# Attention phase: softmax row reciprocals moved from GpSimd to the Vector engine, with the rotary step queued behind the next group's score maxima

A Trainium2 kernel in raw Bass, reviewed for correctness before it was run.

## The reference

~~~python
import numpy as np
import jax
import jax.numpy as jnp
def _softmax(x, axis=-1):
    return jax.nn.softmax(x, axis=axis)
def _gelu(x):
    return jax.nn.gelu(x, approximate=True)
def _silu(x):
    return jax.nn.silu(x)
def _sigmoid(x):
    return jax.nn.sigmoid(x)
def _layernorm(x, axis=-1, eps=1e-05):
    m = jnp.mean(x, axis=axis, keepdims=True)
    v = jnp.var(x, axis=axis, keepdims=True)
    return (x - m) / jnp.sqrt(v + eps)
def _scatter_add(tgt, idx, src, axis=0):
    return tgt.at[idx].add(src)
def _segment_sum(src, seg, n):
    return jax.ops.segment_sum(src, seg, n)
kernel_name = 'mk_xattn_ffn_d1_seqx_r2_a51e40'
def setup_inputs(seed: int=0):
    np.random.seed(seed)
    _w = jnp.asarray
    def _rec_inputs():
        import jax
        import jax.numpy as jnp
        _rk = jax.random.key(seed)
        x = 7.22e-05 + 1 * jax.random.normal(jax.random.fold_in(_rk, 1), (16, 256, 512), jnp.float32)
        _lenS = 256 - jax.random.randint(jax.random.fold_in(_rk, 7), (16,), 0, max(1, 256 // 4) + 1, jnp.int32)
        _lenS2 = 256 - jax.random.randint(jax.random.fold_in(_rk, 8), (16,), 0, max(1, 256 // 4) + 1, jnp.int32)
        _ctx_1024P = jax.random.normal(jax.random.fold_in(_rk, 11), (16, 16, 512), jnp.float32)
        _ctx_1024c = jax.random.dirichlet(jax.random.fold_in(_rk, 511), 0.3 * jnp.ones((16,), jnp.float32), (16, 256))
        _ctx_1024t = jnp.einsum('bsk,bkd->bsd', _ctx_1024c, _ctx_1024P)
        _ctx_1024t = _ctx_1024t * jax.lax.rsqrt(jnp.mean(jnp.square(_ctx_1024t)) + 1e-12) * 0.953939
        ctx_1024 = 4.13588e-05 + 0.999923 * (_ctx_1024t + 0.3 * jax.random.normal(jax.random.fold_in(_rk, 611), (16, 256, 512), jnp.float32))
        return (x, ctx_1024)
    x, ctx_1024 = _rec_inputs()
    def _L0_xattn_setup():
        import jax, jax.numpy as jnp
        import numpy as np
        import math
        B, S, D, H = (4, 1024, 512, 16)
        HD = D // H
        def _rope_tables(seq_len, dim, base=10000.0):
            half = dim // 2
            inv_freq = 1.0 / base ** (jnp.arange(half, dtype=jnp.float32) / half)
            angles = jnp.arange(seq_len, dtype=jnp.float32)[:, None] * inv_freq[None, :]
            return (jnp.cos(angles), jnp.sin(angles))
        def _apply_rope(x, cos, sin):
            half = x.shape[-1] // 2
            x1, x2 = (x[..., :half], x[..., half:])
            c = cos[None, None, :, :]
            s = sin[None, None, :, :]
            return jnp.concatenate([x1 * c - x2 * s, x1 * s + x2 * c], axis=-1)
        key = jax.random.key(seed)
        ks = jax.random.split(key, 7)
        sc = 1.0 / math.sqrt(D)
        return {'Q': jax.random.normal(ks[0], (B, S, D), jnp.float32), 'K': jax.random.normal(ks[1], (B, S, D), jnp.float32), 'V': jax.random.normal(ks[2], (B, S, D), jnp.float32), 'Wq': jax.random.normal(ks[3], (D, D), jnp.float32) * sc, 'bq': jnp.zeros((D,), jnp.float32), 'Wk': jax.random.normal(ks[4], (D, D), jnp.float32) * sc, 'bk': jnp.zeros((D,), jnp.float32), 'Wv': jax.random.normal(ks[5], (D, D), jnp.float32) * sc, 'bv': jnp.zeros((D,), jnp.float32), 'Wo': jax.random.normal(ks[6], (D, D), jnp.float32) * sc, 'bo': jnp.zeros((D,), jnp.float32)}
    _L0_xattn_all = _L0_xattn_setup()
    _L0_xattn_in = {k: v for k, v in _L0_xattn_all.items() if k in ('Wq', 'bq', 'Wk', 'bk', 'Wv', 'bv', 'Wo', 'bo')}
    del _L0_xattn_all
    def _L0_ffn_setup():
        import jax, jax.numpy as jnp
        import numpy as np
        BLOCK = 32
        W_BITS = 4
        ACT_BITS = 16
        def act_qdq(x):
            qmax = 2.0 ** (ACT_BITS - 1) - 1.0
            scale = jnp.maximum(jnp.max(jnp.abs(x)) / qmax, 1e-12)
            return jnp.clip(jnp.round(x / scale), -qmax - 1.0, qmax) * scale
        def fixed_qdq_u16(x):
            scale = 1.0 / 65536.0
            return jnp.clip(jnp.round(x / scale), 0.0, 65535.0) * scale
        def lpbq_dequant(w):
            O, I = w.shape
            qmax = 2.0 ** (W_BITS - 1) - 1.0
            wb = w.reshape(O, I // BLOCK, BLOCK)
            s = jnp.maximum(jnp.max(jnp.abs(wb), axis=-1, keepdims=True) / qmax, 1e-12)
            wq = jnp.clip(jnp.round(wb / s), -qmax - 1.0, qmax) * s
            return wq.reshape(O, I)
        key = jax.random.key(seed)
        k1, k2, k3, k4 = jax.random.split(key, 4)
        B, S, H, I = (2, 2048, 512, 1536)
        x = jax.random.normal(k1, (B, S, H), jnp.float32)
        w_gate = jax.random.normal(k2, (I, H), jnp.float32) * 0.02
        w_up = jax.random.normal(k3, (I, H), jnp.float32) * 0.02
        w_down = jax.random.normal(k4, (H, I), jnp.float32) * 0.02
        return {'x': x, 'w_gate': w_gate, 'w_up': w_up, 'w_down': w_down}
    _L0_ffn_all = _L0_ffn_setup()
    _L0_ffn_in = {k: v for k, v in _L0_ffn_all.items() if k in ('w_gate', 'w_up', 'w_down')}
    del _L0_ffn_all
    return {'x': x, 'ctx_1024': ctx_1024, 'L0_xattn_Wq': _L0_xattn_in['Wq'], 'L0_xattn_bq': _L0_xattn_in['bq'], 'L0_xattn_Wk': _L0_xattn_in['Wk'], 'L0_xattn_bk': _L0_xattn_in['bk'], 'L0_xattn_Wv': _L0_xattn_in['Wv'], 'L0_xattn_bv': _L0_xattn_in['bv'], 'L0_xattn_Wo': _L0_xattn_in['Wo'], 'L0_xattn_bo': _L0_xattn_in['bo'], 'L0_ffn_w_gate': _L0_ffn_in['w_gate'], 'L0_ffn_w_up': _L0_ffn_in['w_up'], 'L0_ffn_w_down': _L0_ffn_in['w_down']}
def reference(x, ctx_1024, L0_xattn_Wq, L0_xattn_bq, L0_xattn_Wk, L0_xattn_bk, L0_xattn_Wv, L0_xattn_bv, L0_xattn_Wo, L0_xattn_bo, L0_ffn_w_gate, L0_ffn_w_up, L0_ffn_w_down):
    import jax
    import jax.numpy as jnp
    def _L0_xattn_ref(Q, K, V, Wq, bq, Wk, bk, Wv, bv, Wo, bo):
        import jax, jax.numpy as jnp
        import numpy as np
        import math
        B, S, D, H = (4, 1024, 512, 16)
        HD = D // H
        def _rope_tables(seq_len, dim, base=10000.0):
            half = dim // 2
            inv_freq = 1.0 / base ** (jnp.arange(half, dtype=jnp.float32) / half)
            angles = jnp.arange(seq_len, dtype=jnp.float32)[:, None] * inv_freq[None, :]
            return (jnp.cos(angles), jnp.sin(angles))
        def _apply_rope(x, cos, sin):
            half = x.shape[-1] // 2
            x1, x2 = (x[..., :half], x[..., half:])
            c = cos[None, None, :, :]
            s = sin[None, None, :, :]
            return jnp.concatenate([x1 * c - x2 * s, x1 * s + x2 * c], axis=-1)
        bs, n, _ = Q.shape
        q = (Q @ Wq.T + bq).reshape(bs, n, H, HD).transpose(0, 2, 1, 3)
        k = (K @ Wk.T + bk).reshape(bs, n, H, HD).transpose(0, 2, 1, 3)
        v = (V @ Wv.T + bv).reshape(bs, n, H, HD).transpose(0, 2, 1, 3)
        cos, sin = _rope_tables(n, HD)
        q = _apply_rope(q, cos, sin)
        k = _apply_rope(k, cos, sin)
        scores = jnp.einsum('bhqd,bhkd->bhqk', q, k) / math.sqrt(HD)
        causal = jnp.tril(jnp.ones((n, n), dtype=bool))
        scores = jnp.where(causal[None, None], scores, -jnp.inf)
        probs = jax.nn.softmax(scores, axis=-1)
        out = jnp.einsum('bhqk,bhkd->bhqd', probs, v)
        out = out.transpose(0, 2, 1, 3).reshape(bs, n, D)
        return out @ Wo.T + bo
    def _L0_ffn_ref(x, w_gate, w_up, w_down):
        import jax, jax.numpy as jnp
        import numpy as np
        BLOCK = 32
        W_BITS = 4
        ACT_BITS = 16
        def act_qdq(x):
            qmax = 2.0 ** (ACT_BITS - 1) - 1.0
            scale = jnp.maximum(jnp.max(jnp.abs(x)) / qmax, 1e-12)
            return jnp.clip(jnp.round(x / scale), -qmax - 1.0, qmax) * scale
        def fixed_qdq_u16(x):
            scale = 1.0 / 65536.0
            return jnp.clip(jnp.round(x / scale), 0.0, 65535.0) * scale
        def lpbq_dequant(w):
            O, I = w.shape
            qmax = 2.0 ** (W_BITS - 1) - 1.0
            wb = w.reshape(O, I // BLOCK, BLOCK)
            s = jnp.maximum(jnp.max(jnp.abs(wb), axis=-1, keepdims=True) / qmax, 1e-12)
            wq = jnp.clip(jnp.round(wb / s), -qmax - 1.0, qmax) * s
            return wq.reshape(O, I)
        x = act_qdq(x)
        up = act_qdq(x @ lpbq_dequant(w_up).T)
        gate = act_qdq(x @ lpbq_dequant(w_gate).T)
        sig = fixed_qdq_u16(jax.nn.sigmoid(gate))
        gate = act_qdq(gate * sig)
        o = act_qdq(gate * up)
        return o @ lpbq_dequant(w_down).T
    x = x + _L0_xattn_ref(_layernorm(x, axis=-1), ctx_1024, ctx_1024, L0_xattn_Wq, L0_xattn_bq, L0_xattn_Wk, L0_xattn_bk, L0_xattn_Wv, L0_xattn_bv, L0_xattn_Wo, L0_xattn_bo)
    x = x + _L0_ffn_ref(_layernorm(x, axis=-1), L0_ffn_w_gate, L0_ffn_w_up, L0_ffn_w_down)
    return x
_drawn_inputs = setup_inputs
def setup_inputs(seed=0):
    import zlib
    import numpy as np
    out = dict(_drawn_inputs(seed))
    spreads = {'L0_xattn_bq': (0.0, 0.433),
     'L0_xattn_bk': (0.0, 0.8),
     'L0_xattn_bv': (0.0, 0.1),
     'L0_xattn_bo': (0.0, 0.1)}
    factors = {}
    for name, (base, spread) in spreads.items():
        noise = np.random.default_rng([zlib.crc32(name.encode()), seed]).standard_normal(out[name].shape)
        drawn = base * np.exp(spread * noise) if base else spread * noise
        out[name] = jnp.asarray(drawn.astype(out[name].dtype))
    for name, factor in factors.items():
        out[name] = (out[name] * factor).astype(out[name].dtype)
    return out
~~~

## The kernel before

This version passed the check below.

Parts that the change does not touch are left out, as marked.

~~~python
from contextlib import ExitStack, contextmanager
import concourse.bass as bass
from concourse import mybir
ALU = mybir.AluOpType
ACT = mybir.ActivationFunctionType
AX = mybir.AxisListType
F32 = mybir.dt.float32
F16 = mybir.dt.float16
BF16 = mybir.dt.bfloat16
I32 = mybir.dt.int32
I16 = mybir.dt.int16
U16 = mybir.dt.uint16
REDUCE = bass.bass_isa.ReduceOp
P = 128
BATCH, SEQ, D = 16, 256, 512
HEADS, HD = 16, 32
INNER = 1536
DC = D // P
TT = SEQ // P
IC = INNER // P
HG = P // HD
GROUPS = HEADS // HG
QBLOCK = 32
LN_EPS = 1e-5
STEP_FLOOR = 1e-12
TINY = 1e-30
EXPONENT = 0x7F800000
MAGIC = 1.5 * 2.0 ** 23
SCORE_SCALE = float(HD) ** -0.5
MASKED = -1e30
WMAX = 7.0
QMAX = 32767.0
SIG = 65536.0
HALF_TURN = [(k + HD // 2) % HD for k in range(HD)]
MATS = ("q", "k", "v", "o", "gate", "up", "down", "ctx")
MQ, MK, MV, MO, MG, MU, MD, MC = range(8)
class Tally:
    def __init__(self, start=0, by=1):
        self.value, self.by, self.made = start, by, 0
    def next(self):
        self.made += 1
        self.value = self.value + self.by
        return self.value
class Ring:
    def __init__(self, banks):
        self.banks, self.at = banks, 0
        self.fills = [Tally() for _ in range(banks)]
    def next(self):
        b = self.at % self.banks
        self.at += 1
        return b, self.fills[b].next()
@contextmanager
def loop(eng, lo, hi, tallies):
    start = [t.value for t, _ in tallies]
    with eng.Fori(lo, hi) as i:
        for (t, n), v in zip(tallies, start):
            t.value, t.made = v + (i - lo) * (t.by * n), 0
        yield i
        for k, (t, n) in enumerate(tallies):
            assert t.made == n, ("tally", k, "made", t.made, "said", n)
    for (t, n), v in zip(tallies, start):
        t.value = v + t.by * n * (hi - lo)
def row(view, i):
    if isinstance(i, int):
        return view[i]
    v = view[bass.ds(i, 1)]
    names = "abcd"[: len(v.shape) - 2]
    return v.rearrange(f"z p {' '.join(names)} -> (z p) {' '.join(names)}")
def split_scales(dve, link, dst_inv, dst_half, peak, power):
    link(dve.tensor_scalar(peak, peak, TINY, None, ALU.max))
# ... lines 71 to 73 left out
def prepare(nc, io, keep):
    CH, RB = 4, 4
    n_ffn, n_ctx = 3 * IC // CH, BATCH * TT // CH
    n_peak = 4 + n_ffn + n_ctx
    with ExitStack() as ctx:
        def buf(name, shape, dt):
            return ctx.enter_context(nc.sbuf_tensor(name, shape, dt))
        def sem(name):
            return ctx.enter_context(nc.semaphore(name))
# ... lines 83 to 97 left out
        banks = ctx.enter_context(nc.psum_tensor("prep_banks", [P, 4, D], F32))
        bias_bank = ctx.enter_context(nc.psum_tensor("bias_bank", [P, D], F32))
# ... lines 100 to 124 left out
        def _(sp):
            for k in range(4):
                sp.dma_start(raw_attn[:, k * CH:(k + 1) * CH, :], attn_loads[k]).then_inc(attn_in[k], 16)
            for name in ("cos", "sin", "bqk", "bv", "bias_row"):
                sp.dma_start(keep[name][:, :], io[name]).then_inc(const_in, 16)
            for k in range(n_ffn + n_ctx):
                if k >= RB:
                    sp.wait_ge(peak_done, 4 + k - RB + 1)
                src = ffn_loads[k] if k < n_ffn else ctx_loads[:, (k - n_ffn) * CH:(k - n_ffn + 1) * CH, :]
                sp.dma_start(raw[:, k % RB, :, :], src).then_inc(raw_in[k % RB], 16)
            quantised = Tally()
            lo = Tally(4 * DC)
# ... lines 137 to 140 left out
                for b in range(2):
                    sp.wait_ge(w_quantised, quantised.next())
                    sp.dma_start(w_raw[:, b, :], row(io["ffn_w"], i * 2 + (2 + b))).then_inc(w_in[b], 16)
                for b in range(2):
                    sp.wait_ge(lo_ready, lo.next())
                    sp.dma_start(row(stores, i * 2 + b), parts[:, b]).then_inc(parts_stored[b], 16)
            for b in range(2):
                sp.wait_ge(lo_ready, lo.next())
                sp.dma_start(row(stores, units - 2 + b), parts[:, b]).then_inc(parts_stored[b], 16)
            for b in range(2):
                sp.wait_ge(parts_stored[b], 16 * (units // 2) + 16)
        @block.gpsimd
        def _(pool):
            pool.memset(keep["ident"][:, :], 0.0).then_inc(pool_step, 1)
            pool.memset(keep["ident_b"][:, :], 0.0).then_inc(pool_step, 1)
            pool.memset(keep["mask"][:, :], 0.0).then_inc(pool_step, 1)
            pool.memset(keep["minus_half"][:, :], -0.5).then_inc(pool_step, 1)
            pool.memset(ones[:, :], 1.0).then_inc(pool_step, 1)
            pool.memset(keep["minus_one"][:, :], -1.0).then_inc(pool_step, 1)
            pool.wait_ge(pool_step, 6)
            for name in ("ident", "ident_b"):
                pool.affine_select(out=keep[name][:, :], in_=keep[name][:, :], compare_op=ALU.not_equal, fill=1.0,
                                   base=0, pattern=[[-1, P]], channel_multiplier=1).then_inc(ident_ready, 1)
            for at in (0, P):
                diag = keep["mask"][:, at:at + P]
                pool.affine_select(out=diag, in_=diag, compare_op=ALU.is_ge, fill=MASKED,
                                   base=0, pattern=[[-1, P]], channel_multiplier=1).then_inc(ident_ready, 1)
            pool.wait_ge(peaks_joined, 1)
            pool.partition_all_reduce(top8[:, :], peak8[:, :], P, REDUCE.max).then_inc(top_ready, 1)
        @block.vector
        def _(dve):
            done = Tally()
            def link(ins):
                ins.then_inc(dve_step, 1)
                dve.wait_ge(dve_step, done.next())
            fills = [0] * RB
            for k in range(n_peak):
                if k < 4:
                    dve.wait_ge(attn_in[k], 16)
                    src = raw_attn[:, k * CH:(k + 1) * CH, :]
                else:
                    b = (k - 4) % RB
                    fills[b] += 16
                    dve.wait_ge(raw_in[b], fills[b])
                    src = raw[:, b, :, :]
                dve.tensor_reduce(peak[:, k:k + 1], src, AX.XY, ALU.max, apply_absolute_value=True).then_inc(peak_done, 1)
            dve.wait_ge(peak_done, n_peak)
            dve.tensor_copy(peak8[:, 0:4], peak[:, 0:4]).then_inc(dve_step, 1)
            done.next()
            per = IC // CH
            dve.tensor_reduce(peak8[:, 4:7], peak[:, 4:4 + 3 * per].rearrange("p (m k) -> p m k", k=per), AX.X,
                              ALU.max).then_inc(dve_step, 1)
            done.next()
            link(dve.tensor_reduce(peak8[:, 7:8], peak[:, 4 + 3 * per:n_peak], AX.X, ALU.max))
# ... lines 195 to 274 left out
        def _(act):
# ... lines 276 to 278 left out
            for u in range(4 * DC):
# ... lines 280 to 282 left out
                if m == MO:
                    act.activation(wo32[:, :, r * P:(r + 1) * P], src, ACT.Copy).then_inc(wo_ready, 1)
                act.activation(keep["attn_hi"][:, m, :, r * P:(r + 1) * P], src, ACT.Copy,
                               scale=keep["inv"][:, m:m + 1]).then_inc(hi_ready, 1)
# ... lines 287 to 338 left out
def attend(nc, io, keep):
    RING = 4
    FILLS = 4 * GROUPS + TT + 2 * TT + TT + GROUPS + TT
    with ExitStack() as ctx:
        def buf(name, shape, dt):
            return ctx.enter_context(nc.sbuf_tensor(name, shape, dt))
        def sem(name):
            return ctx.enter_context(nc.semaphore(name))
# ... lines 347 to 380 left out
        score_banks = ctx.enter_context(nc.psum_tensor("score_banks", [P, HG, D], F32))
        banks = ctx.enter_context(nc.psum_tensor("ring_banks", [P, RING, D], F32))
# ... lines 383 to 400 left out
        def _(sp):
            def turn(i, steps, par):
# ... lines 403 to 415 left out
                if "out" in names:
                    sp.wait_ge(x2_ready, TT * i)
                    sp.dma_start(row(x2_tiles, i - 1), x2[:, :, :]).then_inc(x2_stored, 16)
                    b, n = ring_job(steps)
                    sp.wait_ge(emptied[b], n + 1)
                    sp.dma_start(row(io["xt2"], i - 1), xt2[:, :, :]).then_inc(xt2_stored, 16)
                else:
                    ring_job(steps)
            ring = Ring(RING)
            def ring_job(steps):
                count = {"turn_p": 3, "apply": 1, "value": TT, "turn": 2 * TT, "out": TT, "query_key": 1, "turn_x2": TT}
                mine = None
                for s, _ in steps:
                    for _ in range(count.get(s, 0)):
                        last = ring.next()
                    if s == "turn_x2":
                        mine = last
                return mine
            turns(sp, turn, [(f, FILLS, RING) for f in ring.fills])
            sp.wait_ge(x2_stored, 16 * BATCH)
            sp.wait_ge(xt2_stored, 16 * BATCH)
        @block.gpsimd
        def _(pool):
            def turn(i, steps, par):
                for s, g in steps:
                    if s == "norm":
                        pool.wait_ge(var_ready, i + 3)
                        pool.tensor_tensor(rstd[:, :], var_eps[:, :], keep["minus_half"][:, :],
                                           ALU.pow).then_inc(rstd_ready, 1)
                    if s == "out":
                        pool.wait_ge(var2_ready, i)
                        pool.tensor_tensor(rstd2[:, :], var_eps2[:, :], keep["minus_half"][:, :],
                                           ALU.pow).then_inc(rstd2_ready, 1)
                    if s == "residual":
                        pool.wait_ge(res_loaded, i * 16 + 16)
                        if not isinstance(i, int) or i > 0:
                            pool.wait_ge(x2_ready, i * TT)
                        pool.tensor_tensor(xb[:, :, :], x_res[:, :, :],
                                           keep["bias_row"][:, :].unsqueeze(1).to_broadcast([P, TT, D]),
                                           ALU.add).then_inc(xb_ready, 1)
                    if s == "scores":
                        pool.wait_ge(exped, i * GROUPS + (g + 1))
                        pool.tensor_tensor(per_sum[:, g % 2], row_sum[:, g % 2],
                                           keep["minus_one"][:, :].rearrange("p (q h) -> p q h", q=2),
                                           ALU.pow).then_inc(sums_ready, 1)
                        pool.wait_ge(sums_ready, i * GROUPS + (g + 1))
                        pr, ps = prob[:, g % 2], per_sum[:, g % 2]
                        pool.tensor_tensor(pr[:, :, 0:P], pr[:, :, 0:P],
                                           ps[:, 0, :].unsqueeze(2).to_broadcast([P, HG, P]), ALU.mult)
                        pool.tensor_tensor(pr[:, :, P:3 * P], pr[:, :, P:3 * P],
                                           ps[:, 1, :].unsqueeze(2).to_broadcast([P, HG, 2 * P]),
                                           ALU.mult).then_inc(normed, 1)
            turns(pool, turn, [])
        @block.vector
        def _(dve):
            ring = Ring(RING)
            done = Tally()
            def link(ins):
                ins.then_inc(dve_step, 1)
                dve.wait_ge(dve_step, done.next())
            def mean_and_var(st, mean, var_eps):
                dve.tensor_tensor(mean[:, :], st[:, :, 1], st[:, :, 4], ALU.add).then_inc(dve_step, 1)
                done.next()
                dve.tensor_tensor(half_gap[:, :], st[:, :, 1], st[:, :, 4], ALU.subtract).then_inc(dve_step, 1)
                done.next()
                link(dve.tensor_tensor(spread[:, :], st[:, :, 2], st[:, :, 5], ALU.add))
                dve.tensor_scalar(mean[:, :], mean[:, :], 0.5, None, ALU.mult).then_inc(dve_step, 1)
                done.next()
                link(dve.tensor_scalar(half_gap[:, :], half_gap[:, :], 0.5, None, ALU.mult))
                dve.tensor_scalar(spread[:, :], spread[:, :], 1.0 / D, LN_EPS, ALU.mult, ALU.add).then_inc(dve_step, 1)
                done.next()
                link(dve.tensor_tensor(half_gap[:, :], half_gap[:, :], half_gap[:, :], ALU.mult))
                return dve.tensor_tensor(var_eps[:, :], spread[:, :], half_gap[:, :], ALU.add)
            def turn(i, steps, par):
                for s, g in steps:
                    if s == "norm":
                        dve.wait_ge(x_loaded, i * 16 + 48)
                        for t in range(TT):
                            ins = dve.bn_stats(stats[:, t, :], x_in[:, t, :])
                            if t == TT - 1:
                                link(ins)
                        mean_and_var(stats, mean, var_eps).then_inc(var_ready, 1)
                        dve.wait_ge(rstd_ready, i + 3)
                        for t in range(TT):
                            last = dve.tensor_scalar(xn[:, t, :], x_in[:, t, :], mean[:, t:t + 1], rstd[:, t:t + 1],
                                                     ALU.subtract, ALU.mult)
                        last.then_inc(xn_ready, 1)
                    if s == "turn":
                        for k in range(2 * TT):
                            b, n = ring.next()
                            dve.wait_ge(turn_hi, i * (2 * TT) + (2 * TT + k + 1))
                            t = k % TT
                            src = banks[:, b, :].rearrange("p (c o) -> p c o", c=DC)
                            if k < TT:
                                dve.tensor_tensor(xt[:, 1, :, t * P:(t + 1) * P], src, xt[:, 0, :, t * P:(t + 1) * P],
                                                  ALU.subtract).then_inc(emptied[b], 1)
                            else:
                                dve.scalar_tensor_tensor(
                                    out=ct[:, 1, :, t * P:(t + 1) * P], in0=src, scalar=keep["inv"][:, MC:MC + 1],
                                    in1=ct[:, 0, :, t * P:(t + 1) * P], op0=ALU.mult,
                                    op1=ALU.subtract).then_inc(emptied[b], 1)
                    if s == "value":
                        for _ in range(TT):
                            ring.next()
                    if s == "query_key":
                        b, n = ring.next()
                        src = raw[:, g % 2]
                        sin = keep["sin"][:, :].unsqueeze(1).to_broadcast([P, 2, SEQ])
                        cos = keep["cos"][:, :].unsqueeze(1).to_broadcast([P, 2, SEQ])
                        dve.wait_ge(emptied[b], n + 1)
                        link(dve.tensor_tensor(by_sin[:, :, :], src, sin, ALU.mult))
                        dve.tensor_tensor(by_cos[:, :, :], src, cos, ALU.mult).then_inc(raw_used, 1)
                        dve.stream_shuffle(sin_turned[:, :, :].rearrange("p a t -> p (a t)"),
                                           by_sin[:, :, :].rearrange("p a t -> p (a t)"), HALF_TURN).then_inc(dve_step, 1)
                        dve.wait_ge(dve_step, done.next())
                        dve.tensor_tensor(qk[:, g], by_cos[:, :, :], sin_turned[:, :, :], ALU.add).then_inc(rotated, 1)
                    if s == "scores":
                        dve.wait_ge(scored, i * GROUPS + (g + 1))
                        dve.tensor_reduce(neg_max[:, 0, :], score_banks[:, :, 0:P], AX.X, ALU.max,
                                          negate=True).then_inc(dve_step, 1)
                        done.next()
                        link(dve.tensor_reduce(neg_max[:, 1, :], score_banks[:, :, P:3 * P], AX.X, ALU.max, negate=True))
                        dve.tensor_scalar(neg_max[:, :, :], neg_max[:, :, :], SCORE_SCALE, None,
                                          ALU.mult).then_inc(max_ready, 1)
                    if s == "turn_p":
                        ring.next(), ring.next()
                        b, n = ring.next()
                        dve.wait_ge(filled[b], n)
                        dve.tensor_copy(pt1[:, :, :], banks[:, b, :].rearrange("p (h q) -> p h q", h=HG)).then_inc(emptied[b], 1)
                    if s == "apply":
                        ib = i - 1 if g == GROUPS - 1 else i
                        b, n = ring.next()
                        dve.wait_ge(heads_hi, ib * GROUPS + (g + 1))
                        dve.tensor_tensor(ot[:, 1, g, :], banks[:, b, 0:SEQ], ot[:, 0, g, :],
                                          ALU.subtract).then_inc(emptied[b], 1)
                    if s == "out":
                        if not isinstance(i, int) or i > 1:
                            dve.wait_ge(x2_stored, i * 16 - 16)
                        dve.wait_ge(xb_ready, i)
                        for t in range(TT):
                            b, n = ring.next()
                            dve.wait_ge(filled[b], n)
                            dve.scalar_tensor_tensor(out=x2[:, t, :], in0=banks[:, b, :], scalar=keep["back"][:, 2:3],
                                                     in1=xb[:, t, :], op0=ALU.mult, op1=ALU.add).then_inc(emptied[b], 1)
                            dve.wait_ge(emptied[b], n + 1)
                            dve.bn_stats(stats2[:, t, :], x2[:, t, :]).then_inc(x2_ready, 1)
                        dve.wait_ge(x2_ready, i * TT)
# ... lines 563 to 577 left out
        def _(act):
# ... lines 579 to 582 left out
            def exps(i, g):
                act.wait_ge(max_ready, i * GROUPS + (g + 1))
                for h in range(HG):
                    for part, (lo, hi) in enumerate(((0, P), (P, 3 * P))):
                        last = act.activation(prob[:, g % 2, h, lo:hi], score_banks[:, h, lo:hi], ACT.Exp,
                                              bias=neg_max[:, part, h:h + 1], scale=SCORE_SCALE,
                                              accum_out=row_sum[:, g % 2, part, h:h + 1])
                last.then_inc(exped, 1)
            def turn(i, steps, par):
                pending = None
                for s, g in steps:
# ... lines 594 to 596 left out
                    if s == "turn":
                        for k in range(2 * TT):
# ... lines 599 to 602 left out
                            if k < TT:
                                act.activation(xt[:, 0, :, t * P:(t + 1) * P], src, ACT.Copy).then_inc(turn_hi, 1)
                            else:
                                act.activation(ct[:, 0, :, t * P:(t + 1) * P], src, ACT.Copy,
                                               scale=keep["inv"][:, MC:MC + 1]).then_inc(turn_hi, 1)
                    if s == "value":
                        for t in range(TT):
                            b, n = ring.next()
                            act.wait_ge(filled[b], n)
                            act.activation(v[:, par, t, :], banks[:, b, :], ACT.Copy).then_inc(emptied[b], 1)
                    if s == "query_key":
                        b, n = ring.next()
                        act.wait_ge(filled[b], n)
                        act.wait_ge(raw_used, i * GROUPS + (GROUPS + g + 1))
                        act.activation(raw[:, g % 2, 0, :], banks[:, b, 0:SEQ], ACT.Identity,
                                       bias=keep["bqk"][:, g:g + 1], scale=keep["back"][:, 0:1])
                        act.activation(raw[:, g % 2, 1, :], banks[:, b, SEQ:2 * SEQ], ACT.Identity,
                                       bias=keep["bqk"][:, DC + g:DC + g + 1],
                                       scale=keep["back"][:, 1:2]).then_inc(emptied[b], 1)
                    if s == "scores":
                        pending = (i, g)
                    if s == "turn_p":
                        for half in range(2):
                            b, n = ring.next()
                            act.wait_ge(filled[b], n)
                            act.activation(pt0[:, 2 * half:2 * half + 2, :],
                                           banks[:, b, :].rearrange("p (h q) -> p h q", h=2),
                                           ACT.Copy).then_inc(emptied[b], 1)
                        ring.next()
                        if pending is not None:
# ... lines 633 to 641 left out
                    if s == "turn_x2":
                        if not isinstance(i, int) or i > 1:
                            act.wait_ge(xt2_stored, i * 16 - 16)
                        for t in range(TT):
                            b, n = ring.next()
                            act.wait_ge(filled[b], n)
                            act.activation(xt2[:, :, t * P:(t + 1) * P],
                                           banks[:, b, :].rearrange("p (c o) -> p c o", c=DC),
                                           ACT.Copy).then_inc(emptied[b], 1)
                if pending is not None:
                    exps(*pending)
            turns(act, turn, [(f, FILLS, RING) for f in ring.fills])
        @block.tensor
        def _(pe):
            ring = Ring(RING)
            attn_hi, attn_lo, ident = keep["attn_hi"], keep["attn_lo"], keep["ident"]
            def fill():
                b, n = ring.next()
                pe.wait_ge(emptied[b], n)
                return b, n
            def three(out, pairs):
# ... lines 663 to 669 left out
            def turn(i, steps, par):
                for s, g in steps:
# ... lines 672 to 692 left out
                    if s == "query_key":
                        if g == 0:
                            pe.wait_ge(emptied[turned[0]], turned[1])
                        b, n = fill()
                        cols = slice(g * P, (g + 1) * P)
# ... lines 698 to 702 left out
                    if s == "scores":
                        pe.wait_ge(rotated, i * GROUPS + (g + 1))
                        if g > 0 or not isinstance(i, int) or i > 0:
                            pe.wait_ge(exped, i * GROUPS + g)
                        for h in range(HG):
                            f = slice(h * HD, (h + 1) * HD)
# ... lines 709 to 717 left out
                    if s == "turn_p":
                        ib = i - 1 if g == GROUPS - 1 else i
                        pe.wait_ge(normed, ib * GROUPS + (g + 1))
                        outs = []
                        for half in range(2):
# ... lines 723 to 734 left out
                    if s == "apply":
                        vp = v[:, 1 - par if g == GROUPS - 1 else par]
                        b, n = fill()
                        for k, n_out in outs:
                            pe.wait_ge(emptied[k], n_out)
                        for h in range(HG):
                            cols = slice((g * HG + h) * HD, (g * HG + h + 1) * HD)
# ... lines 742 to 749 left out
                    if s == "out":
                        pe.wait_ge(emptied[heads_out[0]], heads_out[1])
                        for t in range(TT):
                            b, n = fill()
# ... lines 754 to 765 left out
N = 512
TOK = BATCH * SEQ
NG = TOK // N
W2 = 2 * N
PIECES = TOK // W2
def hold(eng, sem, value, held):
    eng.wait_ge(sem, value)
    eng.sem_inc(held, 1)
class Scales:
# ... lines 775 to 786 left out
def project(nc, io, keep, sc, xq, qg, phase):
    up = phase == "up"
    turns_of_2 = IC // 2
    with ExitStack() as ctx:
        def buf(name, shape, dt):
            return ctx.enter_context(nc.sbuf_tensor(f"{phase}_{name}", shape, dt))
        def sem(name):
            return ctx.enter_context(nc.semaphore(f"{phase}_{name}"))
        ST, CB = 2, 4
# ... lines 796 to 805 left out
        banks = ctx.enter_context(nc.psum_tensor(f"{phase}_banks", [P, 4, 2, N], F32))
# ... lines 807 to 823 left out
        def _(sp):
# ... lines 825 to 840 left out
            def weights(i, b):
                sp.wait_ge(filled, fills.value)
                sp.dma_start(w[:, b], row(w_units, i * 2 + (2 + b))).then_inc(w_in[b], 16)
            acts = Tally()
# ... lines 845 to 882 left out
        def _(pe):
            weights_in = [Tally(by=16), Tally(by=16)]
            emptied = Tally(-4)
            def turn(i, first):
                for a in range(2):
                    pe.wait_ge(w_in[a], weights_in[a].next())
                    for j in range(PIECES):
# ... lines 890 to 893 left out
                        else:
                            pe.wait_ge(staged, emptied.next())
                        for half in range(2):
                            n = 2 * j + half
# ... lines 898 to 910 left out
        def _(act):
# ... lines 912 to 918 left out
            def evacuate(j):
                act.wait_ge(filled, fills.next())
                act.wait_ge(peaked, free.next())
                act.wait_ge(stored[j % ST], store[j % ST].next())
                act.activation(stage[:, j % ST, :], banks[:, j].rearrange("p h n -> p (h n)"), ACT.Copy,
                               scale=back).then_inc(staged, 1)
            per_turn = [(fills, 2 * PIECES), (free, 2 * PIECES)] + [(t, 2 * PIECES // ST) for t in store]
            if not up:
# ... lines 927 to 979 left out
        def _(dve):
            done = Tally()
            def link(ins):
                ins.then_inc(dve_step, 1)
                dve.wait_ge(dve_step, done.next())
            pieces = Tally()
            if not up:
# ... lines 987 to 1013 left out
            def join():
                for _ in range(2 * PIECES):
                    all_peaks.next()
                dve.wait_ge(peaked, all_peaks.value)
                link(dve.tensor_tensor(run_peak[:, :], run_peak[:, :], peaks[:, :], ALU.max))
            per_turn = [(pieces, 2 * PIECES), (all_peaks, 2 * PIECES)]
# ... lines 1020 to 1032 left out
            with loop(dve, 0, third, per_turn + [(done, 2 * n_chain + 2), (sigs, n_chain), (acts, n_chain)]) as i:
                c = 0
                for a in range(2):
                    for j in range(PIECES):
                        peak_of(a, j)
                        for _ in range(2):
# ... lines 1039 to 1045 left out
                            c += 1
                dve.wait_ge(act_done, acts.value)
                link(dve.tensor_tensor(act_run[:, :], act_run[:, :], act_peaks[:, :], ALU.max))
                join()
# ... lines 1050 to 1055 left out
            with loop(dve, 0, third, per_turn + [(done, n_chain + 1), (sigs, n_chain), (written, n_chain)]) as i:
                c = 0
                for a in range(2):
                    for j in range(PIECES):
                        peak_of(a, j)
                        for _ in range(2):
                            b = c % CB
                            dve.wait_ge(act_done, written.value)
                            dve.wait_ge(sig_ready, sigs.next())
                            link(dve.tensor_scalar(sig_steps[:, :], chain[:, b, :], SIG, SIG - 1.0, ALU.mult, ALU.min))
# ... lines 1066 to 1070 left out
def find_product_peak(nc, io, keep, sc, qg):
    CB = 4
    with ExitStack() as ctx:
        def buf(name, shape, dt):
            return ctx.enter_context(nc.sbuf_tensor("peak_" + name, shape, dt))
        def sem(name):
            return ctx.enter_context(nc.semaphore("peak_" + name))
# ... lines 1078 to 1123 left out
        def _(dve):
            done = Tally()
            def link(ins):
                ins.then_inc(dve_step, 1)
                dve.wait_ge(dve_step, done.next())
            link(dve.tensor_reduce(run_peak[:, 0:1], run_peak[:, :], AX.X, ALU.max))
            dve.tensor_copy(run_peak[:, 1:2], run_peak[:, 0:1]).then_inc(joined, 1)
# ... lines 1131 to 1135 left out
            with loop(dve, 0, IC, [(done, PIECES // 2 + 1), (ready, PIECES)]) as m:
                for j in range(PIECES):
                    dve.wait_ge(steps_ready, ready.next())
                    dve.wait_ge(steps_used, ready.value)
                    if j % 2 == 0:
                        dve.sem_inc(held, 1)
# ... lines 1142 to 1146 left out
                    else:
                        dve.tensor_tensor_reduce(out=product[:, 0, :], in0=a_size[:, :], in1=u_steps[:, 0, :], scale=1.0,
                                                 scalar=0.0, op0=ALU.mult, op1=ALU.max,
                                                 accum_out=peaks[:, j:j + 1]).then_inc(steps_used, 1)
                dve.wait_ge(steps_used, ready.value + 2)
                link(dve.tensor_tensor(run_peak[:, 0:PIECES], run_peak[:, 0:PIECES], peaks[:, :], ALU.max))
            link(dve.tensor_reduce(run_peak[:, 0:1], run_peak[:, 0:PIECES], AX.X, ALU.max))
# ... lines 1154 to 1158 left out
def project_down(nc, io, keep, sc, qg):
    PR = IC // 2
    UB = 3
    TG = N // P
    with ExitStack() as ctx:
        def buf(name, shape, dt):
            return ctx.enter_context(nc.sbuf_tensor("down_" + name, shape, dt))
        def sem(name):
            return ctx.enter_context(nc.semaphore("down_" + name))
# ... lines 1168 to 1173 left out
        banks = ctx.enter_context(nc.psum_tensor("down_banks", [P, TG, D], F32))
# ... lines 1175 to 1259 left out
        def _(dve):
# ... lines 1261 to 1263 left out
            def link(ins):
                ins.then_inc(dve_step, 1)
                dve.wait_ge(dve_step, done.next())
            def multiply(n, q, first):
                dve.wait_ge(u_ready, us.next())
# ... lines 1269 to 1274 left out
            def parts(par, q, free):
# ... lines 1276 to 1279 left out
                dve.tensor_tensor(oq[:, par, 1, 2 * q:2 * q + 2, :], o_steps[:, q % 2], oq[:, par, 0, 2 * q:2 * q + 2, :],
                                  ALU.subtract).then_inc(split, 1)
            def add(t):
                dve.wait_ge(filled, fills.next())
                dve.wait_ge(x2_loaded[t], x2s[t].next())
                dve.scalar_tensor_tensor(out=y[:, t, :], in0=banks[:, t, :], scalar=sc["d_back"], in1=y[:, t, :],
                                         op0=ALU.mult, op1=ALU.add).then_inc(summed, 1)
            def group(n, par, first, before, before2, free):
                for q in range(PR):
# ... lines 1289 to 1306 left out
        def _(pe):
            ready, sums = Tally(), Tally(-TG)
            def group(par, first):
                for _ in range(PR):
                    ready.next()
                for t in range(TG):
                    if t == 0:
                        pe.wait_ge(split, ready.value)
                    if first:
                        sums.next()
# ... lines 1317 to 1331 left out
def feed_forward(nc, io, keep):
    with ExitStack() as ctx:
        def buf(name, shape, dt):
            return ctx.enter_context(nc.sbuf_tensor(name, shape, dt))
# ... lines 1336 to 1338 left out
        keep["w_down_in"] = ctx.enter_context(nc.semaphore("w_down_in"))
        qg = buf("qg", [P, IC * TOK], I16)
        with ExitStack() as wide:
            xq = wide.enter_context(nc.sbuf_tensor("xq", [P, 2, NG, DC, N], F16))
# ... lines 1343 to 1347 left out
def build(nc, io):
    def scratch(name, shape, dt):
        return nc.dram_tensor(name + "_dram", shape, dt, kind="Internal").ap()
    io["w_parts"] = scratch("w_parts", (3 * IC, P, 2, DC, P), F16)
    io["x2"] = scratch("x2", (BATCH, SEQ, D), F32)
    io["xt2"] = scratch("xt2", (BATCH, P, DC, SEQ), F32)
    io["gates"] = scratch("gates", (IC, P, TOK), F32)
    io["ups"] = scratch("ups", (IC, P, TOK), F32)
    with ExitStack() as ctx:
        keep = {
            "half": ctx.enter_context(nc.sbuf_tensor("half", [P, 8], F32)),
            "x2_peak": ctx.enter_context(nc.sbuf_tensor("x2_peak", [P, 1], F32)),
        }
        with ExitStack() as first:
            def buf(name, shape, dt):
                keep[name] = first.enter_context(nc.sbuf_tensor(name, shape, dt))
            buf("ident", [P, P], F32)
            buf("ident_b", [P, P], BF16)
            buf("mask", [P, 2 * P], BF16)
            buf("minus_half", [P, TT], F32)
            buf("minus_one", [P, 2 * HG], F32)
            buf("inv", [P, 8], F32)
            buf("back", [P, 3], F32)
            buf("cos", [P, SEQ], F32)
            buf("sin", [P, SEQ], F32)
            buf("bqk", [P, 2 * DC], F32)
            buf("bv", [P, DC], F32)
            buf("bias_row", [P, D], F32)
            buf("attn_hi", [P, 4, DC, D], F16)
            buf("attn_lo", [P, 4, DC, D], F16)
            prepare(nc, io, keep)
            attend(nc, io, keep)
        feed_forward(nc, io, keep)
def kernel(x, ctx_1024, L0_xattn_Wq, L0_xattn_bq, L0_xattn_Wk, L0_xattn_bk, L0_xattn_Wv, L0_xattn_bv,
           L0_xattn_Wo, L0_xattn_bo, L0_ffn_w_gate, L0_ffn_w_up, L0_ffn_w_down):
    import numpy as np
    import concourse.bacc as bacc
    from concourse.bass_utils import run_bass_kernel_spmd as run
    half = HD // 2
    freq = (1.0 / 10000.0 ** (np.arange(half, dtype=np.float32) / np.float32(half))).astype(np.float32)
    angle = (np.arange(SEQ, dtype=np.float32)[None, :] * freq[:, None]).astype(np.float32)
    cos, sin = np.cos(angle), np.sin(angle)
    heads = P // HD
    units = lambda w: np.asarray(w).reshape(-1, P, D)
    arrays = {
# ... lines 1393 to 1401 left out
        "cos": np.tile(np.concatenate([cos, cos]), (heads, 1)),
        "sin": np.tile(np.concatenate([sin, -sin]), (heads, 1)),
# ... lines 1404 to 1406 left out
    io = {k: nc.dram_tensor(f"in_{k}", v.shape, F32, kind="ExternalInput").ap() for k, v in arrays.items()}
    io["out"] = nc.dram_tensor("out_y", (BATCH, SEQ, D), F32, kind="ExternalOutput").ap()
# ... lines 1409 to 1412 left out
~~~

## The change

The softmax row sums are now inverted by `dve.reciprocal` on the Vector engine instead of a GpSimd `pow`, so the `minus_one` constant goes away and GpSimd only does the two normalising multiplies. The rotary work for a query/key group is collected in a `late` list and issued after the next group's score maxima and probability copy, so those critical steps no longer wait behind it. The last group's rotation crosses into the next turn. There `Ring.back(2)` recovers the bank and fill number of its projection.

~~~diff
--- before.py
+++ after.py
@@ -48,8 +48,11 @@
     def next(self):
         b = self.at % self.banks
         self.at += 1
         return b, self.fills[b].next()
+    def back(self, k):
+        b = (self.at - k) % self.banks
+        return b, self.fills[b].value
 @contextmanager
 def loop(eng, lo, hi, tallies):
     start = [t.value for t, _ in tallies]
     with eng.Fori(lo, hi) as i:
@@ -155,10 +158,9 @@
             pool.memset(keep["ident_b"][:, :], 0.0).then_inc(pool_step, 1)
             pool.memset(keep["mask"][:, :], 0.0).then_inc(pool_step, 1)
             pool.memset(keep["minus_half"][:, :], -0.5).then_inc(pool_step, 1)
             pool.memset(ones[:, :], 1.0).then_inc(pool_step, 1)
-            pool.memset(keep["minus_one"][:, :], -1.0).then_inc(pool_step, 1)
-            pool.wait_ge(pool_step, 6)
+            pool.wait_ge(pool_step, 5)
             for name in ("ident", "ident_b"):
                 pool.affine_select(out=keep[name][:, :], in_=keep[name][:, :], compare_op=ALU.not_equal, fill=1.0,
                                    base=0, pattern=[[-1, P]], channel_multiplier=1).then_inc(ident_ready, 1)
             for at in (0, P):
@@ -453,12 +455,8 @@
                         pool.tensor_tensor(xb[:, :, :], x_res[:, :, :],
                                            keep["bias_row"][:, :].unsqueeze(1).to_broadcast([P, TT, D]),
                                            ALU.add).then_inc(xb_ready, 1)
                     if s == "scores":
-                        pool.wait_ge(exped, i * GROUPS + (g + 1))
-                        pool.tensor_tensor(per_sum[:, g % 2], row_sum[:, g % 2],
-                                           keep["minus_one"][:, :].rearrange("p (q h) -> p q h", q=2),
-                                           ALU.pow).then_inc(sums_ready, 1)
                         pool.wait_ge(sums_ready, i * GROUPS + (g + 1))
                         pr, ps = prob[:, g % 2], per_sum[:, g % 2]
                         pool.tensor_tensor(pr[:, :, 0:P], pr[:, :, 0:P],
                                            ps[:, 0, :].unsqueeze(2).to_broadcast([P, HG, P]), ALU.mult)
@@ -485,10 +483,33 @@
                 dve.tensor_scalar(spread[:, :], spread[:, :], 1.0 / D, LN_EPS, ALU.mult, ALU.add).then_inc(dve_step, 1)
                 done.next()
                 link(dve.tensor_tensor(half_gap[:, :], half_gap[:, :], half_gap[:, :], ALU.mult))
                 return dve.tensor_tensor(var_eps[:, :], spread[:, :], half_gap[:, :], ALU.add)
+            def per_row_sum(i, g):
+                dve.wait_ge(exped, i * GROUPS + (g + 1))
+                dve.reciprocal(per_sum[:, g % 2], row_sum[:, g % 2]).then_inc(sums_ready, 1)
+            def rotate(g, b, n):
+                src = raw[:, g % 2]
+                sin = keep["sin"][:, :].unsqueeze(1).to_broadcast([P, 2, SEQ])
+                cos = keep["cos"][:, :].unsqueeze(1).to_broadcast([P, 2, SEQ])
+                dve.wait_ge(emptied[b], n + 1)
+                link(dve.tensor_tensor(by_sin[:, :, :], src, sin, ALU.mult))
+                dve.tensor_tensor(by_cos[:, :, :], src, cos, ALU.mult).then_inc(raw_used, 1)
+                dve.stream_shuffle(sin_turned[:, :, :].rearrange("p a t -> p (a t)"),
+                                   by_sin[:, :, :].rearrange("p a t -> p (a t)"), HALF_TURN).then_inc(dve_step, 1)
+                dve.wait_ge(dve_step, done.next())
+                dve.tensor_tensor(qk[:, g], by_cos[:, :, :], sin_turned[:, :, :], ALU.add).then_inc(rotated, 1)
             def turn(i, steps, par):
+                names = [s for s, _ in steps]
+                late = []
+                if "scores" in names and "out" in names:
+                    late.append((rotate, (GROUPS - 1, *ring.back(2))))
+                waiting = False
                 for s, g in steps:
+                    if waiting and s != "turn_p":
+                        for f, args in late:
+                            f(*args)
+                        late, waiting = [], False
                     if s == "norm":
                         dve.wait_ge(x_loaded, i * 16 + 48)
                         for t in range(TT):
                             ins = dve.bn_stats(stats[:, t, :], x_in[:, t, :])
@@ -518,26 +539,22 @@
                         for _ in range(TT):
                             ring.next()
                     if s == "query_key":
                         b, n = ring.next()
-                        src = raw[:, g % 2]
-                        sin = keep["sin"][:, :].unsqueeze(1).to_broadcast([P, 2, SEQ])
-                        cos = keep["cos"][:, :].unsqueeze(1).to_broadcast([P, 2, SEQ])
-                        dve.wait_ge(emptied[b], n + 1)
-                        link(dve.tensor_tensor(by_sin[:, :, :], src, sin, ALU.mult))
-                        dve.tensor_tensor(by_cos[:, :, :], src, cos, ALU.mult).then_inc(raw_used, 1)
-                        dve.stream_shuffle(sin_turned[:, :, :].rearrange("p a t -> p (a t)"),
-                                           by_sin[:, :, :].rearrange("p a t -> p (a t)"), HALF_TURN).then_inc(dve_step, 1)
-                        dve.wait_ge(dve_step, done.next())
-                        dve.tensor_tensor(qk[:, g], by_cos[:, :, :], sin_turned[:, :, :], ALU.add).then_inc(rotated, 1)
+                        if "scores" in names:
+                            late.append((rotate, (g, b, n)))
+                        else:
+                            rotate(g, b, n)
                     if s == "scores":
                         dve.wait_ge(scored, i * GROUPS + (g + 1))
                         dve.tensor_reduce(neg_max[:, 0, :], score_banks[:, :, 0:P], AX.X, ALU.max,
                                           negate=True).then_inc(dve_step, 1)
                         done.next()
                         link(dve.tensor_reduce(neg_max[:, 1, :], score_banks[:, :, P:3 * P], AX.X, ALU.max, negate=True))
                         dve.tensor_scalar(neg_max[:, :, :], neg_max[:, :, :], SCORE_SCALE, None,
                                           ALU.mult).then_inc(max_ready, 1)
+                        late.append((per_row_sum, (i, g)))
+                        waiting = True
                     if s == "turn_p":
                         ring.next(), ring.next()
                         b, n = ring.next()
                         dve.wait_ge(filled[b], n)
@@ -1364,9 +1381,8 @@
             buf("ident", [P, P], F32)
             buf("ident_b", [P, P], BF16)
             buf("mask", [P, 2 * P], BF16)
             buf("minus_half", [P, TT], F32)
-            buf("minus_one", [P, 2 * HG], F32)
             buf("inv", [P, 8], F32)
             buf("back", [P, 3], F32)
             buf("cos", [P, SEQ], F32)
             buf("sin", [P, SEQ], F32)
~~~

## The check

The check is the build for the chip, then a run in the instruction-level simulator with its race detector on. The run must end, and the outputs must be finite and agree with the reference within bounds. The ways it can end:

A. it passes
B. a data race: two accesses to the same memory (SBUF, PSUM or DRAM) that nothing orders, a PSUM bank conflict among them
C. a semaphore race: a wait that different increments can meet, or an increment or clear that is not ordered with a wait and can change what the wait sees
D. deadlock or hang: instructions wait on each other for ever, whether the build finds the cycle, the simulator stops, or the run times out
E. NaN or inf turns up in an output or on the way
F. wrong values: finite, but they differ from the reference by more than the check allows
G. a read of memory that was never written or still holds another tile's data, or an access out of bounds
H. the build refuses the kernel: no space, an operand or instruction that the hardware rules do not allow, or a check of the builder such as low-precision accumulation
I. the chip stops the program with an error

## The review, before the run

The schedule builder `turns` is not shown. The visible counts imply that turn i handles scores of batch i, `query_key` of batch i+1, and group 3's `turn_p`/`apply` of batch i-1. Slot g then reads `scores g`, `turn_p g-1`, `query_key g`, `apply g-1`.

**Carried rotation (least trusted).** `late` is local, so the `rotate` queued by `query_key 3` is dropped at turn end and must be rebuilt by `late.append((rotate, (GROUPS - 1, *ring.back(2))))`.
- This is right only if exactly one fill follows `query_key 3`. `apply 2` is that fill under the implied order.
- `back` reads the bank's last tally value. With k=2 of 4 banks, that is the fill's own n.
- In the loop, two turns make 2·30 = 60 fills, 15 per bank. The bank index repeats and the symbolic value is set before the body begins.
- Turn -1 has no scores, so it rotates at once. Turn 0 lacks `out` and needs no carry. Turns 1 to 15 each carry one, and turn 16 has no scores.
- Turn 0 runs three rotations, each steady turn 1+3, and turn 15 the last one. With turn -1's four, that makes 64. A steady turn still makes 8 `done` steps for rotation, so the loop's count assertion holds.

**Lost reciprocal at turn end.** There is no final flush. `per_row_sum(i,3)` is issued at the first step that is not `turn_p` after `scores 3`. `apply 2` belongs to the same turn (`ib = i` for g=2), so the flush happens, in turn 15 too.

**`raw[:, g % 2]`.** ACT writes it and DVE reads it after `dve.wait_ge(emptied[b], n + 1)`. By then the bank may have been refilled (query_key p, apply p+1, `turn_p` p+2..p+4) and DVE may have issued the next increment. PE refilled only after ACT's increment, so the increments are ordered and the older threshold still means ACT's write. Reuse is held by `raw_used`: fill F waits for F+1, which with two priming counts needs rotation F-2. That rotation was issued a slot earlier.

**`qk[:, g]`.** Rotation g runs after DVE has seen `scored` for a later group, so PE has finished the old scores g. Scores 3 of batch i waits for 4i+4 in `rotated`. The carried rotation supplies it in slot 0 of the same turn.

**`row_sum`.** DVE waits `exped` for 4i+g+1. ACT overwrites the slot at g+2 only after `max_ready` of g+2, which DVE issues after the reciprocal.

**`per_sum`.** DVE writes slot g%2. GpSimd's reads for g-2 end with `normed`, PE's `turn_p g-2` waits for that, and DVE has waited for its `filled`. The overwrite is ordered.

**`prob`.** GpSimd dropped its own `exped` wait, but `sums_ready` follows DVE's `exped` wait, so ACT's writes are covered transitively.

**Deadlock.** In slot g, DVE publishes `max_ready` before it waits for `exped`. ACT needs only that and the PE's `turn_p g-1`. PE needs `normed` of g-1, whose reciprocal was issued a slot earlier. ACT's `query_key g` needs rotation g-2. GpSimd waits for `sums_ready` before any `norm` or `out`, and DVE flushes before those steps as well. No cycle appears.

**Rotation temporaries.** `by_sin`, `by_cos` and `sin_turned` stay on DVE with the same internal waits, moved as one unit. The moved work touches no PSUM.

**`xt`/`ct`.** DVE's next `turn` writes still follow `turn_hi`. ACT raises it after its own wait on PE's `query_key 3`, so postponing rotation loses no ordering.

**Setup.** Five memsets remain and the wait is 5. No other visible use of `minus_one` or of a `pool_step` count of 6 exists, though hidden lines could hold one.

**Numerics.** Causal rows contain their own maximum, so each sum is near 1 or more. The Trainium skill's ScalarE page sends reciprocals to VectorE, and its VectorE page describes a hardware iterative divide. Operand shapes match.

Chances: A 83%, B 5%, C 2%, D 5%, E 1%, F 1%, G 1%, H 2%, I 0%.

Forecast: A

## The result

The version passed the check.

## Which parts matter

Each of these was run through the same check:

- the change without its part at lines 522 to 531 (from `src = raw[:, g % 2]`) of the kernel before: was refused by the build ("AssertionError: ('tally', 4, 'made', 70, 'said', 66) /   line 467, in attend: @block.vector /   line 599, in _: turns(dve, turn, [(f, FILLS, RING) for f in ring.fills] + [(done, links, 1)])")

## Why

Case A, so the points below explain why the schedule holds. One partial run is shown; slips marked "not run" are derived from the code.

**Each rotation is issued once.** The partial run left the inline block of `query_key` in place and kept the rest of the change. The carried entry, `late.append((rotate, (GROUPS - 1, *ring.back(2))))`, was still queued. The rotation of group 3 then came both at its own step and again in the next turn.

A rotation takes two steps of `done`: the `link` on `by_sin` and the `done.next()` after the shuffle. The refusal says 70 made against 66 said. Four extra steps are two extra rotations, which fits a loop body of two turns. In the full change, `late.append((rotate, (g, b, n)))` replaces the inline work, three rotations and a carried one make four, and the total stays 66.

**The carried bank and fill.** `late` is local to a turn, so group 3's entry is lost at the end and rebuilt. With one fill (`apply` of group 2) after `query_key` of group 3, `(self.at - k) % self.banks` with k=2 names that bank, and no later fill has moved its tally. Rebuilding also gives a fill number valid in the current trip.

With k=1 the rotation would wait for the bank that DVE itself emptied in `apply`, so that wait would no longer be on the increment of ACT's write of `raw`. In the inferred order DVE's earlier `filled` wait in `turn_p` would still follow that write, through PE's refill of the right bank, so the slip might not show in a run (not run).

**`raw` and `qk`.** `dve.wait_ge(emptied[b], n + 1)` needs ACT's drain of that fill. A refill of the bank can only raise the count further, since PE's `fill` waits for `emptied` first. Before a late rotation overwrites `qk[:, g]`, DVE has passed `dve.wait_ge(scored, i * GROUPS + (g + 1))` for a later group. PE has therefore finished the old scores that read it.

**The row sums.** GpSimd no longer waits on `exped`. DVE does, and its reciprocal increments `sums_ready`, which GpSimd waits for. That one wait covers ACT's writes of `prob` as well as `per_sum`. Removing it too would leave the multiplies unordered (not run).

ACT reuses `row_sum` two groups later, behind a `max_ready` that DVE raises after the reciprocal. DVE reuses `per_sum` after `filled` of the older group's `turn_p`, which PE starts only after `normed`.

**No cycle.** DVE raises `max_ready` before it waits on `exped`. In DVE's code order, `per_row_sum` of group g comes before the `turn_p` of g that waits on `filled`. Were the flush to come after that `turn_p`, the waiter on `filled` would stand first and the reciprocal later. PE would wait for `normed`, GpSimd for `sums_ready`, and DVE would never reach the reciprocal: a hang (not run).

The last group's reciprocal also needs a step other than `turn_p` after its scores. In the inferred order `query_key` of group 3 supplies it, or `apply` of group 2 in the turn that has no `query_key`.

**Setup.** Dropping one memset from six goes with `pool.wait_ge(pool_step, 5)`. Leaving 6 would hang GpSimd unless another increment exists (not run).

**Not settled.** The step order lies in `turns`, and the priming of `raw_used` and `emptied` is also left out. Both are inferred from the visible counts. The partial run fixes how many rotations there are. That k=2 names the right bank rests on the inferred order; the pass alone does not show it, since the `filled` wait named above may order the rotation anyway.

## On a chip

The pass leaves open the exact rounding of the Vector reciprocal on the chip and whether the new order is faster; no chip run is shown. The Trainium skill's "SBUF — State Buffer" page says that a Vector instruction with two SBUF inputs can block, or be blocked by, a GpSimd instruction that reads SBUF, so the delayed rotations may compete with the normalising multiplies. That touches time, not values.

## The review in hindsight

The forecast was right. The deciding step was the count under the carried rotation: "A steady turn still makes 8 `done` steps for rotation, so the loop's count assertion holds." The partial run bears it out: leaving the inline block in place adds four steps over two turns, which is one doubled rotation per turn.

Naming `ring.back(2)` as the least trusted place was sound, and so was tying it to "exactly one fill follows `query_key 3`". That condition came from an inferred step order, which the review stated at the outset. The `prob` argument, that `sums_ready` carries the dropped `exped` wait, was also needed and was made.

## What to carry to other kernels

When work is moved from its own step to a later one, count the issues per loop body with the old site removed and with it kept: here a double issue showed as exactly two extra counted steps per turn. When a deferred item crosses into the next loop turn, rebuild its bank and fill number there and count the fills in between. When an engine loses a wait, check that the wait it keeps follows, on the other engine, the one that was dropped.
